# A change to a kernel

A Trainium2 kernel in raw Bass. Each change is traced through the code before it is run; then its result is given, and at the end why.

## The inputs

From the reference program:

~~~python
kernel_name = 'mk_audio_tower_d1_tok_audfeat256_r4_b8ccdb'
~~~

The reference program's inputs, by name, type and shape:

~~~text
x: float32 [128, 375, 64]
L0_tok_A_log: float32 [3, 64, 64]
L0_tok_D: float32 [3, 64]
L0_tok_W_dbc: float32 [3, 129, 64]
L0_tok_W_dt: float32 [3, 64, 1]
L0_tok_b_dt: float32 [3, 64]
L0_attn_Wqkv: float32 [192, 64]
L0_attn_bqkv: float32 [192]
L0_attn_Wproj: float32 [64, 64]
L0_attn_bproj: float32 [64]
L0_attn_temperature: float32 [1, 8, 1, 1]
L0_ffn_router_w1: float32 [64, 32]
L0_ffn_router_b1: float32 [32]
L0_ffn_router_w2: float32 [32, 6]
L0_ffn_router_b2: float32 [6]
L0_ffn_expert_w1: float32 [6, 64, 64]
L0_ffn_expert_b1: float32 [6, 64]
L0_ffn_expert_w2: float32 [6, 64, 64]
L0_ffn_expert_b2: float32 [6, 64]
L0_ffn_expert_w3: float32 [6, 64, 64]
L0_ffn_expert_b3: float32 [6, 64]
~~~

## The kernel

This version passes the check below. Parts that the changes do not touch are left out, as marked.

~~~python
from contextlib import ExitStack
from math import prod
import concourse.bass as bass
from concourse import mybir
ALU = mybir.AluOpType
ACT = mybir.ActivationFunctionType
F32 = mybir.dt.float32
BF16 = mybir.dt.bfloat16
I32 = mybir.dt.int32
AX_X = mybir.AxisListType.X
P = 128
UNDERFLOW = -87.5
CLAMP = 40.0
OVERFLOW = 2.0 ** 60
LN_EPS = 1e-5
NORM_EPS = 1e-12
LN2 = 0.6931471805599453
def audio_tower(nc, x, A_log, Dp, W_dbc, W_dt, b_dt, Wqkv, bqkv, Wproj, bproj, temperature,
                r_w1, r_b1, r_w2, r_b2, e_w1, e_b1, e_w2, e_b2, e_w3, e_b3, out):
    NBATCH, _, E = x.shape
    LAYERS, _, NS = A_log.shape
    H = temperature.shape[1]
    HD = E // H
    NX, _, HID = e_w1.shape
    RH = r_w1.shape[1]
    TOUT = out.shape[1]
    T = [TOUT << (LAYERS - 1 - l) for l in range(LAYERS)]
    GB = 8
    NPAIR = GB // 2
    NG = NBATCH // GB
    COLS = 4 * TOUT
    UNITS = {"A": 0, "B": 0, "C": 1, "D": 2}
    NBANK = {"A": 2, "B": 2, "C": 2, "D": 1}
    WIDE = {"A": COLS, "B": COLS, "C": COLS, "D": COLS // 2}
    FLAG = {"A": 0, "B": 1, "C": 2, "D": 3}
    XJ = 3
    XP = T[0] // XJ
    NEP = NX // 2
# ... lines 39 to 41 left out
    with ctx:
        LINE, GRAIN = 64, 32
        laid = [0]
        def sb(name, shape, dt=F32):
            laid[0] += -(-prod(shape[1:]) * {F32: 4, BF16: 2, I32: 4}[dt] // GRAIN) * GRAIN
            return ctx.enter_context(nc.sbuf_tensor(name, shape, dt))
        def lined(name, shape, dt=F32):
            if laid[0] % LINE:
                sb(f"{name}_gap", [P, GRAIN // 4])
            return sb(name, shape, dt)
        sems = {}
        def sem(name):
            if name not in sems:
                sems[name] = ctx.enter_context(nc.semaphore(name))
            return sems[name]
        ring = ctx.enter_context(nc.psum_tensor("ring", [P, 8, 512], F32))
# ... lines 58 to 97 left out
        least = sb("least", [P, 4])
        decay = lined("decay", [P, LAYERS, NS])
        decay_max = sb("decay_max", [P, LAYERS])
        nbdt_col = sb("nbdt_col", [P, LAYERS])
# ... lines 102 to 122 left out
        GROWS = 9 * NX
# ... lines 124 to 126 left out
        def per_unit(name, extra=0):
            return {u: sb(f"{name}_{u}", [P, NBANK[u] * COLS + extra]) for u in UNITS}
        xin = {u: lined(f"xin_{u}", [XP, 2, XJ, 2, E]) for u in "AB"}
        xs = {u: lined(f"x_{u}", [P, 3, -(-WIDE[u] // 16) * 16])[:, :, 0:WIDE[u]] for u in UNITS}
        soft = per_unit("soft")
        quad = per_unit("quad", 1)
# ... lines 133 to 138 left out
        seen = sb("seen", [P, 4, NG])
        rows = {u: sb(f"rows_{u}", [P, WIDE[u] // 2]) for u in UNITS}
        rows_hi, rows_three = ({u: sb(f"rows_{n}_{u}", [P, WIDE[u] // 2], BF16) for u in UNITS}
                                         for n in ("hi", "three"))
        rows_left = {u: sb(f"rows_left_{u}", [P, WIDE[u] // 2]) for u in UNITS}
        gen_w = sb("gen_w", [P, 2, P])
        gen_a = sb("gen_a", [P, 1])
        h_in = [sb(f"h_in{i}", [P, COLS]) for i in range(2)]
        h_mid = [sb(f"h_mid{i}", [P, COLS]) for i in range(2)]
        KROW = 96
        HEAD = HD + 1
# ... lines 150 to 156 left out
        q_exp = sb("q_exp", [P, NPAIR, 4, TOUT])
        v1 = sb("v1", [KROW + 1, NPAIR, 2 * H, 32])
        pm = [[sb(f"pm{b}{h}", [KROW + 1, 2, 4, TOUT]) for h in range(2)] for b in range(2)]
        yT = sb("yT", [P, NPAIR, 2 * TOUT])
        y_rec = lined("y_rec", [P, 2 * TOUT])
        attT = lined("attT", [P, NPAIR, 2, TOUT])
        rh = sb("rh", [P, COLS])
        oh0 = sb("oh0", [TOUT, GB, NX])
        oh1 = sb("oh1", [TOUT, GB, NX])
        st = sb("st", [TOUT, 8, GB])
        logit, prob, rest, key, ties, both = (sb(n, [TOUT, GB, NX]) for n in ("logit", "prob", "rest", "key", "ties", "both"))
        tie_sum = sb("tie_sum", [TOUT, 1])
        gate = sb("gate", [TOUT, GB, NX])
        gate_rest = sb("gate_rest", [TOUT, GB, NX])
        gate_part = sb("gate_part", [TOUT, GB, E], BF16)
        gateT = sb("gateT", [P, COLS], BF16)
        fin = lined("fin", [P, COLS])
        hid1 = sb("hid1", [P, 2, COLS])
        hid2 = sb("hid2", [P, 2, COLS])
        hidw = [lined(f"hidw{k}", [P, 2, COLS]) for k in range(NEP)]
        WE = LAYERS * 2 * E
        w_bc = hidw[0][:].rearrange("p b c -> p (b c)")[:, 0:WE].rearrange("p (l k e) -> p l k e", l=LAYERS, k=2)
        w_c0 = hidw[1][0:NS, 0, 0:LAYERS * E].rearrange("p (l e) -> p l e", l=LAYERS)
        cols_in = hidw[2][0:4 * LAYERS, 0, 0:P]
        wqkv_in, wv_in = (fin[0:r, P * i:P * i + P].rearrange("p (k e) -> p k e", k=2) for i, r in enumerate((P, E)))
        wp_in = y_rec[0:E, 0:P].rearrange("p (j c) -> p j c", j=4)
        b3, b3_one, b3_left = (attT[:, i].rearrange("p a n -> p (a n)")[:, 0:E] for i in range(3))
        b3_mask_in = attT[:, 3].rearrange("p a n -> p (a n)")[:, 0:16]
        b3_in = attT[0:NX, 0].rearrange("p a n -> p (a n)")[:, E:2 * E]
        b3_to = attT[0:NX, 3].rearrange("p a n -> p (a n)")[:, 16:16 + P]
        osb = lined("osb", [TOUT, GB, E])
        flag_f = sb("flag_f", [1, 1])
        flag_sum = sb("flag_sum", [P, 1])
        flag_i = sb("flag_i", [1, 1], I32)
        ORDER = {
            "pe": ("prep.w0:0/0 A.xT:0/2 prep.w1:0/1 A.row:0/0 B.xT:0/2 B.row:0/2 prep.qkvp:0/0 A.z:0/2 B.dpre:0/4 B.z:0/6 "
                    "A.dpre:0/2 prep.w2:0/0 B.s:0/2 B.b:0/6 B.xT:1/0 A.s:0/4 B.c:0/2 B.row:1/0 A.b:0/4 B.dpre:1/6 A.xT:1/0 "
                    "B.z:1/6 A.c:0/2 B.b:1/0 prep.cen:0/4 A.row:1/5 C.row:0/0 B.s:1/6 A.z:1/0 B.c:1/4 C.dpre:0/4 C.z:0/2 "
                    "A.dpre:1/4 B.xT:2/0 C.b:0/6 C.s:0/2 B.row:2/0 A.b:1/4 C.c:0/0 A.s:1/6 B.dpre:2/2 A.xT:2/0 A.c:1/2 B.z:2/6 "
                    "D.row:0/0 A.row:2/1 B.b:2/4 B.s:2/6 D.dpre:0/2 B.xT:3/2 B.c:2/0 D.z:0/6 C.row:1/3 A.z:2/4 A.dpre:2/2 D.b:0/0 "
                    "D.s:0/6 C.dpre:1/2 C.z:1/4! A.s:2/6! B.row:3/4! C.s:1/2 C.b:1/0! D.c:0/4! B.dpre:3/6 A.xT:3/4! C.c:1/0! "
                    "A.b:2/4! A.row:3/6 att.cen:0/1! att.var:0/3 A.c:2/0! B.b:3/2! att.rs:0/4! B.z:3/6! D.row:1/0 att.qk:0/4 "
                    "D.dpre:1/4 B.s:3/6 C.row:2/0 att.n2:0/1 A.dpre:3/2 B.c:3/0! D.z:1/6! A.z:3/4! C.dpre:2/0! att.nq:0/2 "
                    "C.z:2/6! D.b:1/4! D.s:1/0! B.xT:4/2! C.b:2/2! B.row:4/4! D.c:1/0! att.v:0/5! A.s:3/6! att.s0:0/0,4 "
                    "B.dpre:4/4! C.c:2/2! A.xT:4/0! C.s:2/4! att.cen:1/6! att.y0:0/2! att.s2:0/0,6! A.b:3/2! att.var:1/4! "
                    "att.s1:0/6,4! att.y2:0/0 D.row:2/1 A.c:3/2! att.rs:1/6! att.y1:0/4 B.b:4/2! B.z:4/0! D.dpre:2/4 att.qk:1/6 "
                    "att.s3:0/4,0! C.row:3/7 B.c:4/2! B.s:4/0! A.row:4/5! D.z:2/3! att.n2:1/6 att.y3:0/7! C.dpre:3/2 D.s:2/4 "
                    "D.b:2/6! att.v:1/1! att.nrow:0/0! att.nq:1/2 B.xT:5/4! att.nb0:0/6 att.nb1:0/0! C.z:3/2! A.dpre:4/4! "
                    "C.b:3/6! B.row:5/0! att.proj:0/1 att.s0:1/4,2 C.s:3/0! ffn.cen:0/4! D.c:2/6! att.y0:1/2 A.z:4/4! "
                    "att.s2:1/2,6! C.c:3/0! A.s:4/4 att.cen:2/6! B.dpre:5/0! ffn.var:0/2! att.var:2/3 A.xT:5/6! A.b:4/0! "
                    "ffn.rs:0/2 att.rs:2/4 D.row:3/6! att.y2:1/7! B.z:5/2! ffn.rh:0/6! A.row:5/5! A.c:4/6! D.dpre:3/4! B.b:5/0! "
                    "att.qk:2/2! att.s1:1/6,4! B.s:5/2! ffn.h1_0:0/6! att.n2:2/0! ffn.lg:0/1! D.z:3/4! C.row:4/0! att.y1:1/2! "
                    "att.s3:1/4,6! ffn.h2_0:0/2! att.nq:2/6! C.dpre:4/0 C.z:4/4! att.y3:1/6! D.b:3/0! B.c:5/4! att.v:2/7! "
                    "B.xT:6/2! D.s:3/4! att.nrow:1/6 ffn.gT:0/7! C.b:4/0! A.dpre:5/2! B.row:6/7! ffn.h1_1:0/4! A.z:5/2! "
                    "att.nb0:1/6! att.s0:2/0,4! att.nb1:1/6! ffn.g_0:0/2! C.s:4/0! D.c:3/6! ffn.h2_1:0/4! ffn.h1_2:0/2! "
                    "att.proj:1/7! A.s:5/4! B.dpre:6/2! ffn.cen:1/6 A.xT:6/0! C.c:4/2! att.cen:3/6! A.b:5/4! ffn.g_1:0/6! "
                    "ffn.var:1/2! att.var:3/3! att.y0:2/1! A.row:6/0 ffn.h2_2:0/6! att.s2:2/0,2! att.rs:3/4! ffn.rs:1/6 A.c:5/2! "
                    "att.qk:3/4 ffn.g_2:0/0! ffn.rh:1/6 att.y2:2/3! att.s1:2/4,0! B.b:6/2! D.row:4/6! ffn.lg:1/7 B.z:6/0! "
                    "D.z:4/4! att.y1:2/7! D.dpre:4/0! C.row:5/6 att.n2:3/4! ffn.h1_0:1/0! att.s3:2/4,2! ffn.o:0/6! C.dpre:5/4 "
                    "D.s:4/2! B.s:6/0! att.y3:2/6! ffn.h2_0:1/4! C.z:5/6! att.nq:3/2! B.c:6/0! att.nrow:2/4! B.xT:7/6! "
                    "att.nb1:2/2 att.nb0:2/4 A.dpre:6/0! D.b:4/2! C.b:5/6! ffn.oT:0/4! ffn.gT:1/5! ffn.h1_1:1/0! att.v:3/5! "
                    "B.row:7/3! ffn.g_0:1/0! att.proj:2/4! att.s0:3/6,2! D.c:4/0! C.s:5/4! ffn.h2_1:1/0! B.dpre:7/6! A.z:6/2! "
                    "ffn.cen:2/0! C.c:5/4! att.cen:4/6! ffn.g_1:1/2! A.s:6/0! ffn.h1_2:1/4! A.b:6/2! ffn.var:2/7! att.y0:3/6! "
                    "att.var:4/7! A.xT:7/4! att.s2:3/6,0! att.rs:4/4! ffn.rs:2/2! A.c:6/6! att.qk:4/4 B.b:7/2! att.y2:3/0 "
                    "A.row:7/1! att.s1:3/4,6! B.z:7/0! ffn.h2_2:1/4! ffn.rh:2/2! ffn.g_2:1/6! C.row:6/0! att.n2:4/1 D.row:5/2! "
                    "att.y1:3/3! ffn.lg:2/5! att.s3:3/2,6! D.dpre:5/0 ffn.o:1/4 att.y3:3/3 B.c:7/0! ffn.h1_0:2/6! C.z:6/4! "
                    "A.dpre:7/2! B.s:7/0! D.z:5/6! ffn.h2_0:2/4! att.nq:4/2! att.nrow:3/7! C.dpre:6/4! D.b:5/0! ffn.oT:1/6! "
                    "att.v:4/7! att.nb1:3/4! att.nb0:3/2! D.s:5/0! ffn.gT:2/6! B.xT:8/4! ffn.g_0:2/6 ffn.h1_1:2/2! C.b:6/0! "
                    "att.s0:4/4,6! B.row:8/2! att.proj:3/3! A.z:7/6! D.c:5/0! C.c:6/4! ffn.cen:3/2 ffn.h2_1:2/0! C.s:6/2! "
# ... lines 226 to 229 left out
                    "att.y2:4/4! att.y3:4/5! att.v:5/4! B.c:8/2! ffn.h2_0:3/0 D.s:6/6! ffn.h1_1:3/4! att.nq:5/2! ffn.gT:3/0 "
                    "att.nrow:4/1! A.dpre:8/4! ffn.g_0:3/6 C.s:7/2! ffn.oT:2/1! att.nb0:4/6! att.nb1:4/4! B.xT:9/0! C.b:7/6! "
                    "att.proj:4/4 B.row:9/3! ffn.h2_1:3/0! att.s0:5/2,4! D.c:6/0! A.z:8/6! ffn.h1_2:3/0! ffn.g_1:3/2! B.dpre:9/4! "
                    "A.s:8/6 ffn.cen:4/0! att.cen:6/2 A.b:8/4! A.xT:9/0! att.var:6/2 C.c:7/6! A.row:9/3 ffn.var:4/0! att.y0:5/1! "
                    "att.s2:5/6,2! att.rs:6/0 ffn.h2_2:3/4! ffn.rs:4/6! att.qk:6/0 A.c:8/2! ffn.rh:4/6 B.z:9/4! B.b:9/6! "
                    "D.row:7/2! att.y2:5/3! att.s1:5/4,0! att.n2:6/2! ffn.lg:4/3! ffn.g_2:3/0! D.dpre:7/6! att.y1:5/4 C.row:8/5 "
                    "att.s3:5/0,6! ffn.o:3/4! A.dpre:9/2 D.z:7/6! B.s:9/0! ffn.h1_0:4/4! att.y3:5/3! ffn.oT:3/2! C.dpre:8/4! "
                    "D.s:7/6 D.b:7/0! att.nrow:5/3 att.v:6/2! ffn.gT:4/3! att.nq:6/4! C.z:8/6! ffn.h2_0:4/2! B.c:9/4! "
                    "ffn.h1_1:4/0! att.nb0:5/6! att.nb1:5/2! C.b:8/4! B.xT:10/6! att.s0:6/0,2! B.row:10/6 att.proj:5/7! "
# ... lines 239 to 242 left out
                    "att.s3:6/6,0! ffn.h1_0:5/4! ffn.o:4/3! D.dpre:8/6 att.nq:7/1 att.y3:6/3! A.dpre:10/4! D.s:8/6! C.dpre:9/0! "
                    "C.z:9/2! B.s:10/4! att.nrow:6/0! ffn.h2_0:5/2! D.b:8/6! att.nb1:6/0 B.xT:11/2! ffn.gT:5/5! ffn.oT:4/4! "
                    "C.b:9/0! att.nb0:6/2! B.row:11/4! att.v:7/7! D.c:8/2! ffn.h1_1:5/4! ffn.g_0:5/6! att.proj:6/0! B.c:10/2! "
                    "att.s0:7/4,6! A.z:10/2! ffn.cen:6/0 C.s:9/6! att.cen:8/4 B.dpre:11/2! A.s:10/0! ffn.h2_1:5/4! C.c:9/2! "
# ... lines 247 to 250 left out
                    "ffn.gT:6/7 ffn.h2_0:6/2! D.b:9/0! D.s:9/6! att.nrow:7/4! A.dpre:11/2! ffn.h1_1:6/4! att.nb0:7/6 att.nb1:7/0! "
                    "B.xT:12/2! D.c:9/0! C.b:10/4! C.z:10/6! A.z:11/0! ffn.oT:5/3! att.v:8/2! B.row:12/6! att.proj:7/7! "
                    "att.s0:8/4,2! ffn.g_0:6/0! C.s:10/6! ffn.cen:7/4! att.cen:9/0! ffn.h2_1:6/2! ffn.h1_2:6/4! A.s:11/0! "
                    "B.dpre:12/2! att.y0:8/6! A.xT:12/4! C.c:10/6! att.s2:8/2,0! A.b:11/4! att.var:9/6! ffn.var:7/7! ffn.g_1:6/2! "
# ... lines 255 to 257 left out
                    "att.y3:8/2! att.v:9/3! D.b:10/0! ffn.h2_0:7/6! att.nq:9/4 ffn.gT:7/3! att.nrow:8/2 A.dpre:12/0! B.c:12/6! "
                    "B.xT:13/2! ffn.g_0:7/4! ffn.h1_1:7/0! C.b:11/6! ffn.oT:6/2! att.nb1:8/4! att.nb0:8/0! D.c:10/2! "
                    "ffn.h2_1:7/4! A.z:12/0! att.proj:8/2! B.row:13/3! att.s0:9/6,4! C.c:11/2! A.s:12/0 att.cen:10/4! "
                    "ffn.cen:8/2! C.s:11/6! B.dpre:13/4 A.xT:13/2! ffn.h1_2:7/0! ffn.g_1:7/4! A.row:13/2 ffn.var:8/3! A.b:12/6! "
                    "att.y0:9/0! att.var:10/1! ffn.h2_2:7/4! att.s2:9/2,0! att.rs:10/4! ffn.rs:8/6! A.c:12/0! att.qk:10/4 "
                    "ffn.g_2:7/6! B.b:13/0! ffn.rh:8/2! att.s1:9/6,4! ffn.lg:8/2 att.n2:10/3 B.z:13/6! D.row:11/0! att.y1:9/2! "
                    "C.row:12/4 att.s3:9/6,0! att.y2:9/2! B.s:13/4! D.dpre:11/6! ffn.o:7/3! att.y3:9/2 D.z:11/6! C.dpre:12/4 "
                    "D.b:11/0! ffn.h1_0:8/2! att.nq:10/6! att.nrow:9/4! ffn.oT:7/5! ffn.gT:8/1 D.s:11/2! ffn.h2_0:8/6! "
                    "att.nb0:9/4 att.nb1:9/0! A.dpre:13/2! B.c:13/6! C.z:12/4! ffn.h1_1:8/0! C.b:12/6! B.xT:14/2! att.v:10/5! "
                    "att.proj:9/4! ffn.g_0:8/2! B.row:14/0! A.z:13/6! ffn.h2_1:8/4! D.c:11/0! C.s:12/2! ffn.cen:9/6! "
# ... lines 268 to 271 left out
                    "D.dpre:12/4! att.nq:11/6 att.y3:10/2! B.c:14/0! C.dpre:13/4! C.z:13/6! att.nrow:10/3 D.z:12/0! B.s:14/4! "
                    "A.dpre:14/6! att.nb0:10/2 ffn.oT:8/0! ffn.gT:9/1 att.nb1:10/6! D.s:12/2! D.b:12/0! ffn.h2_0:9/4! att.v:11/7! "
                    "ffn.g_0:9/4! B.xT:15/0! C.b:13/2! ffn.h1_1:9/6! D.c:12/4! B.row:15/1 att.proj:10/0! ffn.h2_1:9/6 A.z:14/4! "
                    "C.c:13/2! att.s0:11/0,6! C.s:13/4! ffn.cen:10/2! ffn.h1_2:9/6! A.s:14/0! att.cen:12/2 B.dpre:15/4! "
# ... lines 276 to 279 left out
                    "C.z:14/4! att.nq:12/0 att.nrow:11/6 D.b:13/2! D.s:13/4! ffn.h2_0:10/6! att.v:12/1! att.nb0:11/4! C.b:14/6! "
                    "A.dpre:15/2! att.nb1:11/0! ffn.oT:9/5! ffn.h1_1:10/2! D.c:13/0! att.proj:11/4 ffn.gT:10/5! A.z:15/6! "
                    "ffn.cen:11/4 ffn.g_0:10/2 C.s:14/0! C.c:14/6! ffn.h2_1:10/4! ffn.h1_2:10/2! att.s0:12/6,4! ffn.g_1:10/2! "
                    "A.s:15/0! att.cen:13/6! att.y0:12/5 att.s2:12/6,2! A.b:15/4! D.row:14/1! att.var:13/0! ffn.var:11/6! "
# ... lines 284 to 286 left out
                    "D.c:14/2! C.z:15/0! att.nrow:12/6 att.v:13/7! att.nb1:12/2 att.nb0:12/0 ffn.h1_1:11/4! ffn.gT:11/2! "
                    "att.proj:12/3 att.s0:13/6,0 ffn.g_0:11/2! C.s:15/4! ffn.cen:12/0! ffn.oT:10/2! att.cen:14/6! C.b:15/0! "
                    "att.y0:13/3 att.var:14/4! ffn.var:12/5! ffn.h2_1:11/6! ffn.h1_2:11/4! ffn.rs:12/2 att.rs:14/6! ffn.g_1:11/0! "
                    "ffn.rh:12/2 C.c:15/4! ffn.h2_2:11/6! att.s2:13/2,0! ffn.g_2:11/4! att.qk:14/6! ffn.lg:12/3! att.s1:13/4,0! "
# ... lines 291 to 462 left out
            "pool": ("prep.masks0:0 prep.pads1:0 prep.masks1:0 A.three:0 B.three:0 prep.pads0:0 prep.pads2:0 B.du:0 A.du:0 "
# ... lines 464 to 487 left out
                    "att.qe:14 D.y:15 ffn.first:13 att.qe:15 ffn.split:13 ffn.first:14 ffn.split:14 ffn.first:15 ffn.split:15"),
            "sp": ("B.load:0 A.load:0 prep.l0:0 A.swap:0 B.swap:0 B.load:1 A.load:1 prep.l1:0 prep.l4:0 B.swap:1 B.load:2 "
                    "A.swap:1 A.load:2 C.swap:0 B.load:3 B.swap:2 D.swap:0 A.swap:2 C.swap:1 A.load:3 B.swap:3 B.load:4 A.swap:3 "
                    "D.swap:1 C.swap:2 A.load:4 B.swap:4 B.load:5 D.swap:2 C.swap:3 A.load:5 A.swap:4 B.load:6 B.swap:5 D.swap:3 "
                    "A.load:6 A.swap:5 C.swap:4 B.load:7 B.swap:6 D.swap:4 C.swap:5 A.load:7 A.swap:6 ffn.store:0 B.swap:7 "
                    "A.load:8 D.swap:5 C.swap:6 B.load:8 A.swap:7 B.load:9 B.swap:8 ffn.store:1 D.swap:6 C.swap:7 A.swap:8 "
                    "A.load:9 B.load:10 B.swap:9 ffn.store:2 D.swap:7 A.load:10 A.swap:9 C.swap:8 ffn.store:3 B.swap:10 D.swap:8 "
                    "B.load:11 A.swap:10 C.swap:9 A.load:11 ffn.store:4 B.swap:11 D.swap:9 A.swap:11 B.load:12 C.swap:10 "
                    "A.load:12 B.load:13 B.swap:12 A.load:13 ffn.store:5 A.swap:12 C.swap:11 D.swap:10 B.swap:13 B.load:14 "
                    "A.load:14 D.swap:11 A.swap:13 ffn.store:6 C.swap:12 B.swap:14 B.load:15 A.swap:14 D.swap:12 A.load:15 "
                    "C.swap:13 ffn.store:7 B.swap:15 A.swap:15 D.swap:13 C.swap:14 ffn.store:8 D.swap:14 ffn.store:9 C.swap:15 "
                    "D.swap:15 ffn.store:10 ffn.store:11 ffn.store:12 ffn.store:13 ffn.store:14 ffn.store:15"),
        }
        SPARE = dict([
# ... lines 502 to 507 left out
            *((job, 6) for job in "ffn.g_2 att.nb0 att.var B.c C.s B.xT ffn.h1_0 A.b B.z D.z ffn.h1_1 D.b ffn.gT A.xT ffn.g_1 att.y2 D.s".split()),
            *((job, 7) for job in "ffn.oT".split()),
        ])
        JOBS = {f"{u}.{j}": (2, f"dve {u}.{r}") for u in UNITS
                for j, r in (("z", "quad"), ("b", "scan"), ("s", "based"), ("c", "carry"))}
        JOBS |= {f"{u}.dpre": (2, f"act {u}.exp") for u in UNITS} | {f"{u}.xT": (2, f"act {u}.x") for u in "AB"}
        JOBS |= {f"{u}.gen": (4, f"dve {u}.carry") for u in UNITS}
        JOBS |= {f"{u}.row": (1, f"act {u}.row") for u in UNITS}
        JOBS |= {f"{w}.{j}": (n, r) for w in ("att", "ffn")
                 for j, n, r in (("cen", 2, f"act {w}.sq"), ("var", 1, f"act {w}.lnv"), ("rs", 2, f"dve {w}.hn"))}
        JOBS |= {"att.qk": (2, "act att.qkb"), "att.n2": (1, "act att.rqk"), "att.nq": (2, "dve att.hat"), "att.v": (1, "act att.v1"),
                 "att.nrow": (1, "act att.nln"), "att.proj": (1, "dve att.mid"),
                 "ffn.rh": (2, "act ffn.rh"), "ffn.lg": (1, "dve ffn.route1"), "ffn.gT": (1, "act ffn.gateT"),
                 "ffn.o": (1, "dve ffn.fin"), "ffn.oT": (1, "act ffn.out")}
        JOBS |= {f"att.s{q}{h}": (2, f"act att.pm{q}{h}") for q in range(4) for h in range(2)}
        PAIRED = {f"att.s{q}": (f"att.s{q}0", f"att.s{q}1") for q in range(4)}
# ... lines 524 to 528 left out
        PARTS = {"dve ffn.route1": ["mx", "shift"],
                 "dve ffn.top": ["sum", "rest", "rsum", "m1", "diff", "oh1"],
                 "pool ffn.split": ["w1", "w", "gate", "hi", "mid", "rest", "lo", "both", "ties"]}
        PARTS |= {f"pool {u}.three": ["left", "mid", "three"] for u in UNITS}
        SSM_STEPS = ["sp swap", "pe row", "act row", "dve most", "pool three", "pe dpre", "act exp", "act ln", "dve delta", "pool du", "act decay",
                     "pe z", "dve quad", "pe b", "dve vin", "dve scan", "pe s", "dve base", "dve based",
                     "pe c", "pe gen", "act gen", "dve carry", "pool y"]
        NORM_STEPS = ["pe cen", "act sq", "pe var", "act lnv", "act rstd", "pe rs", "dve hn"]
        ATT_STEPS = NORM_STEPS + ["pe qk", "act qkb", "act qksq", "pe n2", "act rqk", "act lnorm",
# ... lines 538 to 541 left out
        FFN_STEPS = NORM_STEPS + ["pe rh", "act rh", "pe lg", "dve route1", "pool first", "act prexp", "dve top",
                                  "act topexp", "act topln", "act toprec", "pool split", "pe gT", "act gateT"]
        for k_ in range(NEP):
            FFN_STEPS += [f"pe h1_{k_}", f"act hid1_{k_}", f"pe h2_{k_}", f"act hid2_{k_}", f"pe g_{k_}", f"dve hidw{k_}"]
        FFN_STEPS += ["pe o", "dve fin", "pe oT", "act out", "sp store"]
        IN_ORDER = []
        for u_, steps_ in (("A", ["sp load", "pe xT", "act x"] + SSM_STEPS + ["pool pooled"]),
                           ("B", ["sp load", "pe xT", "act x"] + SSM_STEPS + ["pool pooled"]),
                           ("C", SSM_STEPS + ["pool pooled"]), ("D", SSM_STEPS),
                           ("att", ATT_STEPS), ("ffn", FFN_STEPS)):
            IN_ORDER += [(w_.split()[0], f"{u_}.{w_.split()[1]}") for w_ in steps_]
        def entries(text):
            return [(w, int(g)) for w, g in (entry.split("/")[0].split(":") for entry in text.split())]
        FIRST = {tuple(entry.split("/")[0].split(":")) for entry in ORDER["pe"].split() if entry[-1] == "!"}
        MAIN = {who: entries(ORDER[who]) for who in ORDER}
        for who, steps_ in MAIN.items():
            assert len(set(steps_)) == len(steps_)
        JOBS["prep.flag"] = (1, "dve prep.again")
        JOBS["prep.most"] = (1, "dve prep.mostof")
        JOBS["prep.ends"] = (1, "dve prep.ends")
        for k_ in range(LAYERS):
            JOBS[f"prep.w{k_}"] = (1, f"dve prep.w{k_}")
        JOBS["prep.qkvp"] = (1, "dve prep.qkvp")
        JOBS["prep.cen"] = (1, "dve prep.cen")
        GENERAL = {who: [(w, g) for g in range(NG, 2 * NG) for e, w in IN_ORDER if e == who] for who in ORDER}
        COUNT = {}
        for who_ in ("pe", "act", "dve", "pool"):
            n_ = 0
            for w_, g_ in MAIN[who_] + GENERAL[who_]:
                if w_[2:] == "gen" or (who_ == "act" and w_[:4] == "prep" and w_ not in ("prep.exp", "prep.ends")):
                    continue
                for part in PARTS.get(f"{who_} {w_}", [w_.split(".")[1]]):
                    n_ += 1
                    COUNT[f"{who_} {w_.split('.')[0]}.{part}", g_] = n_
                COUNT[f"{who_} {w_}", g_] = n_
        for g_ in range(2 * NG):
            COUNT["sp A.load", g_] = COUNT["sp B.load", g_] = 64 * (g_ + 1)
            COUNT["sp ffn.store", g_] = 16 * (g_ + 1)
            for u_ in UNITS:
                COUNT[f"sp {u_}.swap", g_] = 32 * (g_ + 1)
        done = {who: sem(f"{who.replace(' ', '_').replace('.', '_')}_done") for who in
                ("pe", "act", "dve", "pool", "sp A.load", "sp B.load", *(f"sp {u}.swap" for u in UNITS), "sp ffn.store")}
        BANK = {(w, g): b for w, b in SPARE.items() for g in range(NG, 2 * NG)}
        for entry in ORDER["pe"].split():
            step_, banks_ = entry.split("/")
            w_, g_ = step_.split(":")
            BANK |= {(job, int(g_)): int(b) for job, b in zip(PAIRED.get(w_, (w_,)), banks_.rstrip("!").split(","))}
        BEFORE = {}
        in_bank = {}
        for step_, g_ in MAIN["pe"] + GENERAL["pe"]:
            for w_ in PAIRED.get(step_, (step_,)):
                here = range(BANK[w_, g_], BANK[w_, g_] + JOBS[w_][0])
                BEFORE[w_, g_] = {in_bank[b] for b in here if b in in_bank}
                in_bank.update({b: (w_, g_) for b in here})
        def waiter(eng):
            seen = {}
            def need(g, *steps, back=0):
                at = {}
                for w in steps:
                    if g >= back:
                        who = w if w[:2] == "sp" else w.split()[0]
                        at[who] = max(at.get(who, 0), COUNT[w, g - back])
                for who, count in at.items():
                    if seen.get(who, 0) < count:
                        eng.wait_ge(done[who], count)
                        seen[who] = count
            return need
        def out_of(job, g):
            return ring[:, BANK[job, g]:BANK[job, g] + JOBS[job][0]]
        def walk(steps, do, late):
            ready = False
            for w, g in steps:
                u, s = w.split(".")
                if not ready and u in ("att", "ffn"):
                    late()
                    ready = True
                do(g, u, s)
        def delta_made(u, g):
            return f"act {u}.ln" if g < NG else f"dve {u}.delta"
        def x_ready(u):
            return {"C": ("pool A.pooled", "pool B.pooled"), "D": ("pool C.pooled",)}.get(u, (f"act {u}.x",))
        def x_read(u):
            return (f"pe {u}.row", f"pe {u}.z", f"dve {u}.quad", f"dve {u}.based", f"pool {u}.du", f"sp {u}.swap")
        def halves(ap):
            return ap.rearrange("p (b c) -> p b c", b=2)
        def qk_made(i, g):
            return out_of("att.qk", g)[:, :, i * COLS // 2:(i + 1) * COLS // 2]
        def b_made(u, g):
            return out_of(f"{u}.b", g).rearrange("p b c -> p (b c)")[:, 512 - WIDE[u]:512 + WIDE[u]]
        def logits_made(g):
            return out_of("ffn.lg", g)[0:TOUT, 0, 0:GB * NX].rearrange("m (b e) -> m b e", e=NX)
        def columns(ap, u):
            return ap.rearrange("p (q t) -> p q t", t=T[UNITS[u]])[:, :, 1:]
        NFIRST, NSSM, NQKVP, NLATE, MASKS = 7, 2, 4, 31, 37
        prep = {n: sem(f"prep_{n}") for n in
# ... lines 637 to 639 left out
        def _(sp):
            n = {"first": 0, "qkvp": 0, "late": 0}
            def load(dst, src, of):
                sp.dma_start(dst, src, allow_slow_non_contiguous=True).then_inc(prep[of], 16)
                n[of] += 1
            def load_x(u, first, which=range(4)):
                for b in which:
                    sp.dma_start(xin[u][:, b // 2, :, (b % 2) ^ (b // 2), :],
                                 x[bass.ds(first + (0 if u == "A" else 4) + b, 1), 0:T[0], :].rearrange(
                                     "b (p j) e -> p (b j) e", j=XJ)).then_inc(done[f"sp {u}.load"], 16)
            load_x("A", 0, (2, 3))
            load(w_bc[:, :, 0, :], W_dbc[:, 1:1 + 2 * NS, :].rearrange("l r e -> r l e"), "first")
# ... lines 652 to 660 left out
            def prepare(s):
                for k in range(2):
                    half = slice(E * k, E * k + E)
                    if s == "l0":
                        for i in range(2):
                            load(rw2[E * k:E * k + RH, i, k ^ i, :], r_w2, "late")
                        load(rb1_col[E * k:E * k + RH, :], r_b1.rearrange("(e a) -> e a", a=1), "late")
                    if s == "l1":
                        if k == 0:
                            load(b3_in, e_b3, "late")
                    if s == "l4":
                        for b in range(2):
                            load(w2[half, :, b, :], e_w2.rearrange("(c k) h f -> k h c f", k=2)[k ^ b], "late")
                        load(w3[half, :, :], e_w3.rearrange("(c k) h o -> k h c o", k=2)[k], "late")
                if s == "l0":
                    load(rw1[:, 0:RH], r_w1[None].broadcast_to([2, E, RH]), "late")
                    load(rw2[RH:RH + 1].rearrange("r i k e -> r (i k) e"),
                         r_b2.rearrange("(a c e) -> a c e", a=1, c=1).broadcast_to([1, 4, NX]), "late")
            need = waiter(sp)
            def do(g, u, s):
                if u == "prep":
                    prepare(s)
                if s == "load" and g > 0:
                    need(g, f"pe {u}.xT", back=1)
                    load_x(u, g % NG * GB)
                if s == "swap":
                    need(g, *x_ready(u))
                    need(g, f"pe {u}.z", f"pool {u}.du", f"dve {u}.based", back=1)
                    for r in (0, E):
                        sp.dma_start(xs[u][E - r:2 * E - r, 2, :], xs[u][r:r + E, 1, :]).then_inc(done[f"sp {u}.swap"], 16)
                if s == "store":
                    need(g, "act ffn.out")
                    n_out = GB // 2 if g == NG - 1 else GB
                    sp.dma_start(out[bass.ds(g % NG * GB, n_out), :, :].rearrange("b t e -> t b e"),
                                 osb[:, 0:n_out]).then_inc(done["sp ffn.store"], 16)
            walk(MAIN["sp"], do, lambda: None)
            assert n == {"first": 4, "qkvp": 2, "late": NLATE - 16}
            sp.wait_ge(prep["flag"], 1)
            again = sp.value_load(flag_i[0:1, 0:1], min_val=0, max_val=1)
            with sp.If(again != 0):
                sp.wait_ge(done["sp ffn.store"], 16 * NG)
                sp.wait_ge(sem("last_store"), 16)
                walk(GENERAL["sp"], do, lambda: None)
                sp.wait_ge(done["sp ffn.store"], 32 * NG)
            sp.wait_ge(done["sp ffn.store"], 16 * NG)
            sp.wait_ge(sem("last_store"), 16)
        @block.gpsimd
        def _(pool):
            g = nc.gpsimd
            cst = sem("masks")
            g.memset(ident[:], 0.0).then_inc(sem("ident"), 1)
            pool.wait_ge(sem("ident"), 1)
            g.affine_select(out=ident[:], in_=ident[:], compare_op=ALU.not_equal, fill=1.0, base=0,
                            pattern=[[-1, P]], channel_multiplier=1).then_inc(sem("ident"), 1)
            pool.wait_ge(sem("ident"), 2)
            need, me = waiter(pool), done["pool"]
            def prepare(g_, u, s):
                pads = sem(s)
                if s == "masks0":
                    g.memset(sel[:], 0.0).then_inc(cst, 1)
                    g.memset(blk_head[:], 1.0).then_inc(cst, 1)
                    g.memset(head16[:], 1.0).then_inc(cst, 1)
                    g.memset(norm_rows[:], 0.0).then_inc(cst, 1)
                    pool.wait_ge(cst, 4)
                    sv = sel[:].rearrange("r b (x m) -> r (b x) m", x=2)
                    for i in range(6):
                        g.affine_select(out=sv, in_=sv, compare_op=ALU.not_equal, fill=1.0, base=-(E * (i // 3) + 3 * NX * (i % 3)),
                                        pattern=[[-1, NX], [0, HID]], channel_multiplier=1).then_inc(cst, 1)
                        pool.wait_ge(cst, 5 + i)
                    g.affine_select(out=norm_rows[:], in_=norm_rows[:], compare_op=ALU.not_equal, fill=1.0, base=0,
                                    pattern=[[0, 4], [-32, 4], [-HEAD, 2]], channel_multiplier=1).then_inc(cst, 1)
                    g.tensor_copy(ident_bf[:], ident[0:TOUT, 0:TOUT]).then_inc(cst, 1)
                    for off, mult in ((0, 1), (HD - 1, -1)):
                        for t_, c in ((blk_head, HD), (head16, 1)):
                            v = t_[:].rearrange("p (a c) -> p a c", c=c)
# ... lines 736 to 782 left out
            def ssm(g_, u, s):
# ... lines 784 to 792 left out
                if s == "du":
                    need(g_, delta_made(u, g_), f"sp {u}.swap")
                    need(g_, f"dve {u}.vin", f"dve {u}.base", back=1)
                    g.tensor_tensor(halves(du[u][:]), halves(delta[u][:]), xs[u][:, 0::2, :], ALU.mult).then_inc(me, 1)
                if s == "y" and u == "D":
                    need(g_, "dve D.carry", "dve D.based")
                    need(g_, "dve att.mid", back=len(h_in))
                    g.tensor_tensor(h_in[g_ % len(h_in)][:], base[u][:], carry[u][:], ALU.add).then_inc(me, 1)
                elif s == "y":
                    need(g_, f"dve {u}.carry", f"dve {u}.based")
# ... lines 803 to 813 left out
            def attention(g_, u, s):
                if s == "qe":
                    need(g_, "dve att.hat")
                    need(g_, *(f"pe att.s{q}" for q in range(4)), back=1)
                    wide = [P, NPAIR, 4, TOUT]
                    g.tensor_tensor(q_exp[:],
                                    qk[:, 0, :].rearrange("p (q t) -> p q t", q=NPAIR)[:, :, None, :].broadcast_to(wide),
                                    mask_q[:, None, :, None].broadcast_to(wide), ALU.mult).then_inc(me, 1)
            def experts(g_, u, s):
# ... lines 823 to 829 left out
                if s == "split":
                    wide = [TOUT, GB, 3, NX]
                    need(g_, "act ffn.topexp", "dve ffn.oh1")
                    g.tensor_tensor(gate[:], oh1[:], st[:, 6, :, None].broadcast_to([TOUT, GB, NX]), ALU.mult).then_inc(me, 1)
                    need(g_, "pool ffn.w1", "pool ffn.first")
                    g.tensor_tensor(gate_rest[:], oh0[:], gate[:], ALU.add).then_inc(me, 1)
                    need(g_, "pool ffn.w", "act ffn.toprec")
                    g.tensor_tensor(gate[:], gate_rest[:], st[:, 3, :, None].broadcast_to([TOUT, GB, NX]), ALU.mult).then_inc(me, 1)
                    need(g_, "pool ffn.gate")
                    need(g_, "pe ffn.gT", back=1)
# ... lines 840 to 850 left out
            def do(g_, u, s):
                {"att": attention, "ffn": experts, "prep": prepare}.get(u, ssm)(g_, u, s)
# ... lines 853 to 858 left out
        def _(act):
# ... lines 860 to 875 left out
            for dst, src, r in ((wqkv_in, Wqkv[0:P, :], P), (wv_in, Wqkv[P:P + E, :], E)):
                act.dma_start(dst, src[:, None, :].broadcast_to([r, 2, E]), allow_slow_non_contiguous=True).then_inc(prep["qkvp"], 16)
            need, me = waiter(act), done["act"]
            def ssm(g, u, s):
                l = UNITS[u]
# ... lines 881 to 980 left out
            def experts(g, u, s):
# ... lines 982 to 994 left out
                if s == "topln":
                    need(g, "act ffn.topexp")
                    need(g, "act ffn.toprec", back=1)
                    a.activation(st[:, 2, :], st[:, 6, :], ACT.Ln, bias=1.0).then_inc(me, 1)
                if s == "toprec":
                    need(g, "act ffn.topln")
                    need(g, "pool ffn.gate", back=1)
                    a.activation(st[:, 3, :], st[:, 2, :], ACT.Exp, scale=-1.0).then_inc(me, 1)
                if s[:4] == "hid1":
                    k = int(s[5])
                    need(g, f"pe ffn.h1_{k}")
                    need(g, f"pe ffn.h2_{(k - 1) % NEP}", back=0 if k else 1)
                    for h in range(2):
                        ins = a.activation(hid1[:, h], out_of(f"ffn.h1_{k}", g)[:, h, 0:COLS], ACT.Relu,
                                           bias=b1_col[:, h, k:k + 1])
                    ins.then_inc(me, 1)
                if s[:4] == "hid2":
                    k = int(s[5])
                    need(g, f"pe ffn.h2_{k}")
                    need(g, f"dve ffn.hidw{(k - 1) % NEP}", back=0 if k else 1)
                    a.activation(hid2[:], out_of(f"ffn.h2_{k}", g)[:, :, 0:COLS], ACT.Relu, bias=b2_col[:, k:k + 1]).then_inc(me, 1)
                if s == "gateT":
                    need(g, "pe ffn.gT")
                    need(g, *(f"pe ffn.g_{k}" for k in range(NEP)), "pe ffn.o", back=1)
                    wide = TOUT + TOUT % 2
                    a.activation(gateT[:].rearrange("r (q n) -> r q n", q=NPAIR),
                                 out_of("ffn.gT", g)[:, 0, :].bitcast(BF16)[:, 0:NPAIR * wide].rearrange(
                                     "r (q n) -> r q n", q=NPAIR)[:, :, 0:TOUT], ACT.Copy).then_inc(me, 1)
                if s == "out":
                    need(g, "pe ffn.oT")
                    need(g, "sp ffn.store", back=1)
                    if g == NG:
                        act.wait_ge(sem("last_store"), 16)
                    a.activation(osb[:].rearrange("t b e -> t (b e)"), out_of("ffn.oT", g)[0:TOUT, 0, :],
                                 ACT.Copy).then_inc(me, 1)
                    if g == NG - 1:
                        act.wait_ge(me, COUNT["act ffn.out", g])
                        act.dma_start(out[g * GB + GB // 2:(g + 1) * GB, :, :].rearrange("b t e -> t b e"),
                                      osb[:, GB // 2:GB]).then_inc(sem("last_store"), 16)
            def load(dst, src):
                act.dma_start(dst, src, allow_slow_non_contiguous=True).then_inc(prep["late"], 16)
            def prepare(g, u, s):
                if s == "ends":
                    q = sem("ends_exp")
                    need(g, "dve prep.ends")
                    a.activation(least[:], least[:], ACT.Exp).then_inc(q, 1)
                    act.wait_ge(q, 1)
                    a.activation(least[:], least[:], ACT.Ln, bias=1.0).then_inc(me, 1)
                if s == "exp":
                    act.wait_ge(prep["ssm"], 16 * NSSM)
                    a.activation(decay[:], decay[:], ACT.Exp).then_inc(me, 1)
                if s == "l2":
                    for k in range(2):
                        load(bqk_col[E * k:E * k + E, :], bqkv[0:P].rearrange("(c e) -> e c", c=2))
                    load(bv_nat[:], bqkv[P:P + E].rearrange("(a e) -> a e", a=1).broadcast_to([P, E]))
                    load(wp_nat[:], Wproj[None].broadcast_to([2, E, E]))
                    load(bp_col[:], bproj.rearrange("(e a) -> e a", a=1)[None].broadcast_to([2, E, 1]))
                    load(temp_row[:], temperature.rearrange("a (k h) b c -> (a b c) k h", k=1).broadcast_to([P, 2, H]))
                if s == "l3":
                    for k in range(2):
                        for i in range(2):
                            load(w1[E * k:E * k + E, (i ^ k)::2, :], e_w1.rearrange("(c i) d h -> i d c h", i=2)[i])
                if s == "l5":
                    for k in range(2):
                        half = slice(E * k, E * k + E)
                        for j in range(2):
                            load(b1_col[half, j, :], e_b1.rearrange("(c k) h -> k h c", k=2)[k ^ j])
                        load(b2_col[half, :], e_b2.rearrange("(c k) h -> k h c", k=2)[k])
            def do(g, u, s):
                {"att": attention, "ffn": experts, "prep": prepare}.get(u, ssm)(g, u, s)
            def late():
                need(0, "dve prep.late")
# ... lines 1067 to 1072 left out
        def _(pe):
            mm = nc.tensor.matmul
            pe.wait_ge(sem("ident"), 2)
            pe.wait_ge(prep["const"], 13)
            need, me = waiter(pe), done["pe"]
            def bank(g, job):
                for earlier, g_e in BEFORE[job, g]:
                    need(g_e, *JOBS[earlier][1:])
                return out_of(job, g)
            def prepare(g, u, s):
                o = bank(g, f"prep.{s}")[:, 0]
                if s == "most":
                    need(g, "dve prep.most")
                    nc.tensor.transpose(o[0:4, 0:P], most[:], ident[:]).then_inc(me, 1)
                if s == "ends":
                    need(g, "dve prep.mostof")
                    mm(o[:, 0:8], ones_row[:], most_at[:].rearrange("p k u -> p (k u)"), start=True, stop=True).then_inc(me, 1)
                if s == "flag":
                    need(g, "dve prep.flags")
                    mm(o[0:1, 0:1], flag_sum[:], blk_mean[:, 0:1], start=True, stop=False, skip_group_check=True)
                    mm(o[0:1, 0:1], flag_sum[:], blk_mean[:, E:E + 1], start=False, stop=True,
                       skip_group_check=True).then_inc(me, 1)
                if s[0] == "w":
                    l, two = int(s[1]), "r k e -> r (k e)"
                    pe.wait_ge(prep["first"], 16 * NFIRST)
                    mm(o[:, 0:P], w_bc[0:NS, l].rearrange(two), w_c0[:, l, None, :].broadcast_to([NS, 2, E]), start=True, stop=True)
                    if l == 0:
                        mm(o[:, 3 * P:3 * P + 4 * LAYERS], cols_in, ident[0:4 * LAYERS, 0:4 * LAYERS], start=True, stop=True)
                    nc.tensor.transpose(o[:, 2 * P:3 * P], w_bc[:, l].rearrange(two), ident[:]).then_inc(me, 1)
                if s == "cen":
                    need(g, "dve prep.late")
                    pe.wait_ge(prep["late"], 16 * NLATE)
                    mm(o[:, 0:NX * HID], blk_cen[:], w1[:].rearrange("p c h -> p (c h)"), start=True, stop=True)
                    mm(o[:, NX * HID:NX * HID + E], blk_cen[:], rw1[:], start=True, stop=True)
                    mm(o[:, NX * HID + E:NX * HID + 2 * E], b3_to, b3_in, start=True, stop=True).then_inc(me, 1)
                if s == "qkvp":
                    need(g, "dve prep.mean")
                    nc.tensor.transpose(o[:, 0:P], wqkv_in[:].rearrange("r k e -> r (k e)"), ident[:])
                    nc.tensor.transpose(o[:, P:P + E], wv_in[:].rearrange("r k e -> r (k e)"), ident[0:E, 0:E])
                    ins = nc.tensor.transpose(o[:, P + E:P + 2 * E], wp_in[:].rearrange("r j d -> r (j d)"), ident[0:E, 0:E])
                    ins.then_inc(me, 1)
            def ssm(g, u, s):
                l, wide = UNITS[u], WIDE[u]
                if s != "xT":
                    need(0, f"dve prep.w{l}")
# ... lines 1118 to 1361 left out
            def do(g, u, s):
                if (f"{u}.{s}", str(g)) in FIRST:
                    for job in PAIRED.get(f"{u}.{s}", (f"{u}.{s}",)):
                        bank(g, job)
                {"att": attention, "ffn": experts, "prep": prepare}.get(u, ssm)(g, u, s)
            def late():
                need(0, "dve prep.cen")
# ... lines 1369 to 1374 left out
        def _(dve):
# ... lines 1376 to 1414 left out
            dve.wait_ge(made, consts)
            need, me = waiter(dve), done["dve"]
            def prepare(g, u, s):
                c = sem(f"made_{s}")
# ... lines 1419 to 1464 left out
                if s == "flags":
# ... lines 1466 to 1476 left out
                    dve.wait_ge(c, 8)
                    ts(tie_sum[:], tie_sum[:], 2.0 * GB * NG + 0.5, None, ALU.is_gt).then_inc(c, 1)
                    dve.wait_ge(c, 9)
                    tt(flag_sum[0:TOUT], flag_sum[0:TOUT], tie_sum[:], ALU.add).then_inc(c, 1)
# ... lines 1481 to 1573 left out
            def ssm(g, u, s):
                l, wide = UNITS[u], WIDE[u]
                W = 2 * wide
                def made_by(job):
                    need(g, f"pe {u}.{job}")
                    return out_of(f"{u}.{job}", g)[:, :, 0:wide]
# ... lines 1580 to 1634 left out
            def norm(g, u, s):
                w = u[0]
                if s == "hn":
                    need(g, f"pe {u}.rs")
                    need(g, *(("pe att.qk", "pe att.v") if u == "att" else
                              ("pe ffn.rh", "pe ffn.h1_0", "pe ffn.h1_1", "pe ffn.h1_2")), back=1)
                    by = out_of(f"{u}.rs", g)[:, :, 0:COLS // 2]
                    if u == "att":
                        tt(nrm_a[:, :, 0:TOUT].rearrange("p (b q) t -> p b q t", b=2), by.rearrange("p b (q t) -> p b q t", t=TOUT),
                           h_in[g % len(h_in)][:].rearrange("p (b q t) -> p b q t", b=2, t=TOUT), ALU.mult).then_inc(me, 1)
                    else:
                        tt(halves(nrm_f[:]), by, halves(h_mid[g % len(h_mid)][:]), ALU.mult).then_inc(me, 1)
            def attention(g, u, s):
                norm(g, u, s)
# ... lines 1649 to 1666 left out
            def spread(col):
                return col[:, :, None].broadcast_to([TOUT, GB, NX])
            def chosen(g, to, name, made_key):
                q, n_q = sem(f"ties_{name}"), 3 * (g - NG)
                made_key.then_inc(q, 1)
                dve.wait_ge(q, n_q + 1)
                v.tensor_reduce(st[:, 0], key[:], AX_X, ALU.max).then_inc(q, 1)
                dve.wait_ge(q, n_q + 2)
                tt(to[:], key[:], spread(st[:, 0]), ALU.is_equal).then_inc(q, 1)
            def experts(g, u, s):
                norm(g, u, s)
                def step(ins, name):
                    ins.then_inc(me, 1)
                    need(g, f"dve ffn.{name}")
# ... lines 1681 to 1718 left out
                if s == "fin":
                    need(g, "pe ffn.o")
                    need(g, "pe ffn.oT", back=1)
                    tt(fin[:], out_of("ffn.o", g)[:, 0, 0:COLS], h_mid[g % len(h_mid)][:], ALU.add).then_inc(me, 1)
            def do(g, u, s):
                {"att": attention, "ffn": experts, "prep": prepare}.get(u, ssm)(g, u, s)
# ... lines 1725 to 1729 left out
_INS = ["x", "L0_tok_A_log", "L0_tok_D", "L0_tok_W_dbc", "L0_tok_W_dt", "L0_tok_b_dt", "L0_attn_Wqkv",
# ... lines 1731 to 1733 left out
_OUTS = [((128, 93, 64), "float32")]
def kernel(**inputs):
# ... lines 1736 to 1741 left out
    for name in _INS:
        a = _np.ascontiguousarray(inputs[name])
        arrays[f"in_{name}_dram"] = a
        args.append(nc.dram_tensor(f"in_{name}_dram", a.shape, _mybir.dt.from_np(a.dtype), kind="ExternalInput").ap())
    for i, (shape, dtype) in enumerate(_OUTS):
        dt = _mybir.dt.from_np(_np.dtype(dtype))
        args.append(nc.dram_tensor(f"out_{i}_dram", shape, dt, kind="ExternalOutput").ap())
# ... lines 1749 to 1753 left out
~~~

## The check

Each version is built for the chip and then run in the instruction-level simulator with its race detector on. The run must end, and the outputs must be finite and agree with the reference within bounds. A version can fail by a data race, a semaphore race, a deadlock, NaN or inf, wrong values, a read of memory that it has not written, or a refusal by the build. The simulator fills memory that was never written with NaN and refuses most reads of bytes that still belong to an earlier tile. The race detector takes semaphore waits and drains, with what follows from them, as order. Queue order serves between TensorE's matmuls and transposes, except in the row-tile case below; on another engine it does not order a compute instruction's write after an earlier compute instruction's read, whatever the distance. It also counts as data races, when nothing orders them, two engines on one PSUM bank and 32-partition quadrant, reads included; two matmuls from different row tiles of one tiling mode into one bank and quadrant; and two Pool instructions in which different Q7 cores both read or both write the same 16 partitions, the cores being counted from each operand's start partition. A wait on an engine's compute instruction covers its earlier compute instructions. Most reads of SBUF or PSUM bytes last written under another tensor's name are refused, padding included.

## Change 1, to the kernel above

~~~diff
--- before.py
+++ after.py
@@ -184,7 +184,7 @@
         b3_mask_in = attT[:, 3].rearrange("p a n -> p (a n)")[:, 0:16]
         b3_in = attT[0:NX, 0].rearrange("p a n -> p (a n)")[:, E:2 * E]
         b3_to = attT[0:NX, 3].rearrange("p a n -> p (a n)")[:, 16:16 + P]
-        osb = lined("osb", [TOUT, GB, E])
+        osb = [lined(f"osb{i}", [TOUT, GB, E]) for i in range(2)]
         flag_f = sb("flag_f", [1, 1])
         flag_sum = sb("flag_sum", [P, 1])
         flag_i = sb("flag_i", [1, 1], I32)
@@ -692,7 +692,7 @@
                     need(g, "act ffn.out")
                     n_out = GB // 2 if g == NG - 1 else GB
                     sp.dma_start(out[bass.ds(g % NG * GB, n_out), :, :].rearrange("b t e -> t b e"),
-                                 osb[:, 0:n_out]).then_inc(done["sp ffn.store"], 16)
+                                 osb[g % len(osb)][:, 0:n_out]).then_inc(done["sp ffn.store"], 16)
             walk(MAIN["sp"], do, lambda: None)
             assert n == {"first": 4, "qkvp": 2, "late": NLATE - 16}
             sp.wait_ge(prep["flag"], 1)
@@ -1022,15 +1022,15 @@
                                      "r (q n) -> r q n", q=NPAIR)[:, :, 0:TOUT], ACT.Copy).then_inc(me, 1)
                 if s == "out":
                     need(g, "pe ffn.oT")
-                    need(g, "sp ffn.store", back=1)
+                    need(g, "sp ffn.store", back=len(osb))
                     if g == NG:
                         act.wait_ge(sem("last_store"), 16)
-                    a.activation(osb[:].rearrange("t b e -> t (b e)"), out_of("ffn.oT", g)[0:TOUT, 0, :],
+                    a.activation(osb[g % len(osb)][:].rearrange("t b e -> t (b e)"), out_of("ffn.oT", g)[0:TOUT, 0, :],
                                  ACT.Copy).then_inc(me, 1)
                     if g == NG - 1:
                         act.wait_ge(me, COUNT["act ffn.out", g])
                         act.dma_start(out[g * GB + GB // 2:(g + 1) * GB, :, :].rearrange("b t e -> t b e"),
-                                      osb[:, GB // 2:GB]).then_inc(sem("last_store"), 16)
+                                      osb[g % len(osb)][:, GB // 2:GB]).then_inc(sem("last_store"), 16)
             def load(dst, src):
                 act.dma_start(dst, src, allow_slow_non_contiguous=True).then_inc(prep["late"], 16)
             def prepare(g, u, s):
~~~

### Trace

1. The diff by hunk.
   - Allocation: `osb` becomes a list of two SBUF tensors `osb0`, `osb1`, each `[TOUT, GB, E]`.
   - SP `store`: the source becomes `osb[g % len(osb)]`, on the same semaphore `done["sp ffn.store"]`, +16 each.
   - ACT `out`: the reuse wait goes from `back=1` to `back=len(osb)`, that is 2; the destination becomes `osb[g % 2]`.
   - ACT tail: the half store at `g == NG - 1` reads `osb[g % 2]`, on `last_store`.

2. Shapes. `_OUTS` gives 128 x 93 x 64, so NBATCH = 128, TOUT = 93, E = 64, GB = 8, NG = 16. One buffer takes 8*64*4 = 2048 bytes per partition, a multiple of LINE, so the second copy needs no gap. Growth is 2 KiB. The total cannot be formed, because many allocations are left out. The names `osb0` and `osb1` do not clash with a printed one.

3. Are the operands legal? The `activation` writes `osb[i][:]` rearranged to [93, 512] from one PSUM bank, as fp32. The DMA reads `osb[i][:, 0:n_out]` from SBUF. Both have the shapes they had. Every printed use of `osb` is indexed into the list; parts of `experts` and `prepare` are left out and could hold another.

4. Do writer and reader pick the same buffer? `out` for g writes `osb[g % 2]`, and `store` for g does `need(g, "act ffn.out")` and reads `osb[g % 2]`. g = 0 uses osb0, g = 7 uses osb1, g = 15 uses osb1. At g = 15 SP stores `n_out` = 4 batches and ACT stores columns 4:8 of osb1 after `act.wait_ge(me, COUNT["act ffn.out", g])`. All bytes read were written under that name.

5. What did `back=1` give? `COUNT["sp ffn.store", g_] = 16 * (g_ + 1)`. Before, `out` for g waited for 16*g, and store g was issued only after `out` g. So store g-1 had landed before store g could start: one store in flight on this semaphore, and each threshold equalled all increments issued.

6. What does `back=2` give?
   - g = 0 and g = 1: `if g >= back` is false, no wait on the store. `out` 0 writes osb0 and `out` 1 writes osb1.
   - SP issues store 0 after `out` 0 and store 1 after `out` 1. Neither `out` 1 nor any printed SP line before store 1 waits for store 0 to complete.
   - g = 2: the wait is for COUNT at 0, which is 16, and then `out` 2 writes osb0, which store 0 reads.
   - g = 7: the wait is for 16*6 = 96, meant for store 5, while store 6 may already be issued.
   - g = 15: the wait is for 16*14 = 224, meant for store 13, with store 14 possibly in flight.

7. Can the value 16 at g = 2 come from something other than store 0? Both stores add to the same semaphore. The Trainium skill's page "DMA: Bandwidth & Descriptors" states that a DMA's engines each post their own +1, that completion is not FIFO per issuing engine, and that two DMAs in flight on one semaphore can let the wait pass before the first has landed. So, taken alone, the wait for 16 does not name store 0.

8. Does some other chain order store 0 before store 1? In the SP list, between `ffn.store:0` and `ffn.store:1` stand `B.swap:7 A.load:8 D.swap:5 C.swap:6 B.load:8 A.swap:7 B.load:9 B.swap:8`. Their waits name `pe xT`, `x_ready`, `pe z`, `pool du` and `dve based`. The printed waits on `sp ffn.store` are only in ACT `out` and at SP's end. Those steps take time, yet none waits on `sp ffn.store`. At the end of the list, `ffn.store:10` to `ffn.store:15` stand directly together.

9. What follows? The wait at `out` 2 is meetable by either store's increments, and it alone does not order the write of osb0 after store 0's read. The ambiguous wait comes first.

10. The general pass. `if g == NG` waits on `last_store`, and `out` NG writes osb0, while the tail stores of g = 15 read osb1. `out` NG+1 waits for 16*16 = 256, and SP has waited for that value before its own general stores begin, so the first reuse of osb1 closes. The final SP waits, 16*NG and `last_store` 16, count every increment and close too. No wait cycle arises, since the changed wait is only weaker.

11. Weighing. Buffer choice, shapes and final waits hold. The one shared semaphore with two stores outstanding does not: from g = 2 on, the threshold no longer names one store. A semaphore race is forecast at the wait of `ffn.out` g = 2. Remaining doubt is whether the detector treats SP's stores as completing in order.

Verdict before the run: it fails with a semaphore race (chance of passing: 14 in 100).

### Result

The version failed with a semaphore race.

~~~text
SemaphoreRace: Activation (I-4364) waits for semaphore $110 sp_ffn_store_done >= 16, which can be met by SP (I-248) (incremented it to 16) and also by SP (I-281) (incremented it to 32): on hardware the wait may pass after either.
~~~

## Trying a fix

Step 7 found it: Activation's I-4364 is the wait of `ffn.out` g = 2 for 16 on $110, and SP's I-248 and I-281 are likely stores 0 and 1, both outstanding. Each buffer needs its own semaphore and counts, including SP's closing waits; `back=len(osb)` stays.

~~~diff
--- before.py
+++ after.py
@@ -577,9 +577,10 @@
         for g_ in range(2 * NG):
             COUNT["sp A.load", g_] = COUNT["sp B.load", g_] = 64 * (g_ + 1)
-            COUNT["sp ffn.store", g_] = 16 * (g_ + 1)
+            COUNT[f"sp ffn.store{g_ % len(osb)}", g_] = 16 * (g_ // len(osb) + 1)
             for u_ in UNITS:
                 COUNT[f"sp {u_}.swap", g_] = 32 * (g_ + 1)
         done = {who: sem(f"{who.replace(' ', '_').replace('.', '_')}_done") for who in
-                ("pe", "act", "dve", "pool", "sp A.load", "sp B.load", *(f"sp {u}.swap" for u in UNITS), "sp ffn.store")}
+                ("pe", "act", "dve", "pool", "sp A.load", "sp B.load", *(f"sp {u}.swap" for u in UNITS),
+                 *(f"sp ffn.store{i}" for i in range(len(osb))))}
         BANK = {(w, g): b for w, b in SPARE.items() for g in range(NG, 2 * NG)}
         for entry in ORDER["pe"].split():
@@ -693,5 +694,5 @@
                     n_out = GB // 2 if g == NG - 1 else GB
                     sp.dma_start(out[bass.ds(g % NG * GB, n_out), :, :].rearrange("b t e -> t b e"),
-                                 osb[g % len(osb)][:, 0:n_out]).then_inc(done["sp ffn.store"], 16)
+                                 osb[g % len(osb)][:, 0:n_out]).then_inc(done[f"sp ffn.store{g % len(osb)}"], 16)
             walk(MAIN["sp"], do, lambda: None)
             assert n == {"first": 4, "qkvp": 2, "late": NLATE - 16}
@@ -699,9 +700,12 @@
             again = sp.value_load(flag_i[0:1, 0:1], min_val=0, max_val=1)
             with sp.If(again != 0):
-                sp.wait_ge(done["sp ffn.store"], 16 * NG)
+                for i in range(len(osb)):
+                    sp.wait_ge(done[f"sp ffn.store{i}"], 16 * NG // len(osb))
                 sp.wait_ge(sem("last_store"), 16)
                 walk(GENERAL["sp"], do, lambda: None)
-                sp.wait_ge(done["sp ffn.store"], 32 * NG)
-            sp.wait_ge(done["sp ffn.store"], 16 * NG)
+                for i in range(len(osb)):
+                    sp.wait_ge(done[f"sp ffn.store{i}"], 32 * NG // len(osb))
+            for i in range(len(osb)):
+                sp.wait_ge(done[f"sp ffn.store{i}"], 16 * NG // len(osb))
             sp.wait_ge(sem("last_store"), 16)
         @block.gpsimd
@@ -1023,5 +1027,5 @@
                 if s == "out":
                     need(g, "pe ffn.oT")
-                    need(g, "sp ffn.store", back=len(osb))
+                    need(g, f"sp ffn.store{g % len(osb)}", back=len(osb))
                     if g == NG:
                         act.wait_ge(sem("last_store"), 16)
~~~

Store g follows `out` g, which waits for store g-2 on the same semaphore, so each semaphore has one store in flight and every threshold counts all earlier increments. SP's closing waits become 128 and 256 per buffer. One more semaphore is used. The remaining risks are a left-out line that still names `sp ffn.store`, or an order elsewhere that leaned on the old `back=1` wait; both look unlikely. Chance of passing: 87 in 100.

The patched version passed the check.

The run confirms that the patched version passes; it was not run on a chip. The patch cures the fault and keeps two buffers and `back=len(osb)`, at the cost of a semaphore. The forecast's "every threshold counts all earlier increments" is false after `walk(GENERAL["sp"], do, lambda: None)`: SP's last waits ask for 128 when 256 was already waited for, which is harmless. No hunk was tested alone.

## Why change 1 failed

The rule comes from the result's message and from the Trainium skill's page "DMA: Bandwidth & Descriptors": one semaphore per in-flight slot, since a count on a shared one does not name the DMA that raised it. Before the change `back=1` protected these lines, because each store had to land before the next could be issued.

A chip could be harmed (not run). By that page's rule a 93-partition side allows at most 3 engines, as 93 = 3 * 31, so the sequencer posts at least 13 of each 16 at once. Two issued stores give at least 26, past 16 with the older one possibly unfinished; at the end of SP's list, where `ffn.store:10` and `ffn.store:11` stand directly together, `out` 12 may overwrite `osb[0]` under store 10.

The trace in hindsight. Steps 6 and 7 decided it, and they hold. Recounted, 2048 bytes per buffer, 96 at g = 7, 224 at g = 15 and 256 at g = 17 hold too. The result settles step 11's doubt: the detector does not take SP's stores as completing in order. No data race on `osb0` was reported in the failing run; the patched version does not have one, since each buffer's reuse waits on its own store. Step 3 notes that left-out parts could hold another use of `osb`; the wait that failed is printed. Step 10's claim that the final SP waits "count every increment" is false once the general pass has run: `16 * NG` is 256 of the 512 increments then made on that semaphore, which is harmless because `32 * NG` was waited for just before.

To carry over. When a buffer is doubled and its reuse wait moves from one trip back to two, check whether two DMAs can now be in flight on one semaphore; if they can, a wait that does not count the increments of both no longer shows that the older one has landed.
